# A change to a kernel

A Trainium2 kernel in raw Bass. Each change is traced through the code before it is run; then its result is given, and at the end why.

## The inputs

From the reference program:

~~~python
kernel_name = 'mk_adj_preln_d4_adj_r2_3fbf34'
~~~

The reference program's inputs, by name, type and shape:

~~~text
x: float32 [8, 1024, 64]
adj: int32 [8, 1024, 1024]
L0_gnn_W_q: float32 [64, 64]
L0_gnn_W_k: float32 [64, 64]
L0_gnn_W_v: float32 [64, 64]
L1_gnn_Wv: float32 [4, 64, 64]
L1_gnn_bv: float32 [4, 64]
L1_gnn_Wq: float32 [4, 64, 64]
L1_gnn_bq: float32 [4, 64]
L1_gnn_Wk: float32 [4, 64, 64]
L1_gnn_bk: float32 [4, 64]
L2_gnn_lin_w: float32 [64, 64]
L2_gnn_lin_b: float32 [64]
L2_gnn_W_w: float32 [64, 128]
L2_gnn_a: float32 [64, 1]
L3_gnn_W: float32 [64, 64]
L3_gnn_a: float32 [128]
L3_gnn_W_res: float32 [64, 64]
L3_gnn_gamma: float32 [64]
L3_gnn_beta: float32 [64]
~~~

## The kernel

This version passes the check below. Parts that the changes do not touch are left out, as marked.

~~~python
from contextlib import ExitStack
import concourse.bass as bass
from concourse import mybir
F32 = mybir.dt.float32
I32 = mybir.dt.int32
F16 = mybir.dt.float16
BF16 = mybir.dt.bfloat16
U8 = mybir.dt.uint8
ALU = mybir.AluOpType
ACT = mybir.ActivationFunctionType
AX = mybir.AxisListType
P = 128
BANK = 512
LN_EPS = 1e-05
MASKED = -float(2 ** 90)
SLOPE = 0.2
# ... lines 17 to 19 left out
STARTS = 1
MASK_SLOTS = 4
def wait(eng, sem, value):
    if not isinstance(value, int) or value > 0:
        eng.wait_ge(sem, value)
def hold_waits(eng, sems):
    eng.sem_inc(sems["passed"], 1)
class Shared:
    def __init__(self, nc, ctx, B, N, D):
        def sb(name, shape, dt):
            return ctx.enter_context(nc.sbuf_tensor(name, shape, dt))
        def ps(name, shape, dt):
            return ctx.enter_context(nc.psum_tensor(name, shape, dt))
        self.nc, self.B, self.N, self.D, self.NB = nc, B, N, D, N // P
        NB = self.NB
# ... lines 35 to 37 left out
        self.probs_t = sb("probs_t", [P, NB, P], F32)
        self.y = sb("y", [P, 2, NB, D], F32)
        self.centred = sb("centred", [P, NB, D], F32)
        self.square = sb("square", [P, NB, D], F32)
# ... lines 42 to 57 stand in the diff
    def block(self, b, i):
        return self.x[:, bass.ds(b, 1), i, :].rearrange("p a d -> p (a d)")
# ... lines 60 to 63 left out
def wait_for_bank(pe, s, sems, b, K, k, needs):
    if isinstance(b, int) and b == 0:
        wait(pe, sems["fill_copied"], max(k - 3, needs))
    else:
        wait(pe, sems["fill_copied"], b * K + k)
# ... lines 69 to 95 left out
def layer_norm_apply(g, s, sems, b, par, done, y_free):
# ... lines 97 to 100 left out
    s.nc.gpsimd.tensor_tensor(s.y[:, par, :, :], s.centred[:],
                              s.stat[:, 7, :].unsqueeze(2).to_broadcast([P, s.NB, s.D]),
                              ALU.mult).then_inc(sems["y_ready"], 1)
def turn_y(pe, s, par, half, bank):
    for i in range(s.NB // 2):
        last = s.nc.tensor.matmul(bank[0:s.D, i * P:(i + 1) * P], s.y[:, par, half * s.NB // 2 + i, :], s.ident[:],
                                  start=True, stop=True, skip_group_check=True)
    return last
def turn_probs(pe, s, sems, probs, u):
    pe.wait_ge(sems["probs_ready"], u + 1)
    wait(pe, sems["half0_copied"], STARTS + u)
    wait(pe, sems["half1_copied"], STARTS + u)
# ... lines 113 to 142 stand in the diff
    hold_waits(v, sems)
    s.nc.vector.tensor_tensor_reduce(out=out, in0=logits, in1=mask, scale=1.0, scalar=-3e38, op0=ALU.add,
                                     op1=ALU.max, accum_out=s.rowmax[:, slot:slot + 1])
    v.drain()
    s.nc.vector.tensor_scalar(s.negmax[:, slot:slot + 1], s.rowmax[:, slot:slot + 1], bias_scale, None,
                              ALU.mult).then_inc(sems["logits_ready"], 1)
# ... lines 149 to 160 stand in the diff
    for name in NORM_SEMS if normed else []:
        sp.sem_inc(sems[name], 2)
    for name in STARTED:
        if name in sems:
            sp.sem_inc(sems[name], STARTS)
def make_sems(nc, ctx, layer, more=()):
    return {n: ctx.enter_context(nc.semaphore(f"{layer}_{n}")) for n in UNIT_SEMS + list(more)}
def dot_layer(nc, s, layer, heads, w_dram, b_dram, adj_dram=None, x_dram=None):
    B, N, D, NB, H = s.B, s.N, s.D, s.NB, heads
    U = NB * H
    leaky = H > 1
    QK = 2 * H
    PIECES = 2
    WIDTH = s.N // PIECES
    K = 2 + PIECES * QK + H
    LOADS = 2
    AHEAD = 3
    with ExitStack() as ctx:
        def sb(name, shape, dt):
            return ctx.enter_context(nc.sbuf_tensor(f"{layer}_{name}", shape, dt))
        sems = make_sems(nc, ctx, layer, ["mask_kept0", "mask_kept1", "mask_kept2", "mask_kept3", "x_in0", "x_in1", "x_in", "relu_ready", "masked_ready", "bound_ready", "zeros_ready"]
                         + [f"adj_in{i}" for i in range(LOADS)])
        wqk = sb("wqk", [P, QK, 2, D], F32)
        wv = sb("wv", [P, H, D], F32)
        wabs = sb("wabs", [P, QK, D], F32)
        ones = sb("ones", [P, P], F32)
        bound = sb("bound", [P, 12], F32)
# ... lines 188 to 194 stand in the diff
        masked = sb("masked", [P, 2, N], F32) if leaky else None
        acc = sb("acc", [P, D], F32)
# ... lines 197 to 203 stand in the diff
        def fills_before(n):
            return min(K, n if leaky else n + n // 5)
# ... lines 206 to 208 left out
        def _(sp):
            start_sems(sp, sems, normed=adj_dram is None)
# ... lines 211 to 232 left out
                    sp.wait_ge(sems["mask_ready"], m + 1)
# ... lines 234 to 257 left out
                wait(g, sems["logits_ready"], STARTS + MASK_SLOTS * four + i + 1 - MASK_SLOTS)
                hold_waits(g, sems)
                nc.gpsimd.tensor_scalar(s.mask[:, i, :], adj32[:, i % LOADS, :], -MASKED, MASKED, ALU.mult, ALU.add
                                        ).then_inc(sems["mask_ready"], 1)
# ... lines 262 to 265 left out
                wait(g, sems["logits_ready"], STARTS + u - 1)
                nc.gpsimd.tensor_tensor(masked[:, n % 2, :], relu4[:, n % 2, :], s.mask[:, i, :], ALU.add
                                        ).then_inc(sems["masked_ready"], 1)
            def graph(b, par, last_graph):
                for n in range(U):
                    if n == 1:
                        layer_norm_centre(g, s, sems, next_norm(s, b), b + 2)
                    if n == 6:
                        layer_norm_apply(g, s, sems, next_norm(s, b), par, b + 2, b * K + 2)
                    if leaky and not (last_graph and n + 3 >= U):
                        i = ((n + 3) // H) % NB
                        mask_relu((b + (n + 3) // U) * (NB // 2) + i // 2, i % 2, n + 3, b * U + n + 3)
                    if not leaky and not (last_graph and n + AHEAD >= NB):
                        mask(b * (NB // MASK_SLOTS) + (n + AHEAD) // MASK_SLOTS, (n + AHEAD) % MASK_SLOTS)
# ... lines 280 to 296 left out
        def _(pe):
            def fill(b, par, k):
                bank = fill_bank(s, b, k)
                wait_for_bank(pe, s, sems, b, K, k, 0 if k < 2 else 2)
                if k < 2:
                    pe.wait_ge(sems["y_ready"], b + 1)
                    last = turn_y(pe, s, par, k, bank)
                elif k < 2 + PIECES * QK:
                    p, piece = divmod(k - 2, PIECES)
                    last = nc.tensor.matmul(bank[:, 0:WIDTH], wqk[:, p, :, :].rearrange("p a d -> p (a d)"),
                                            s.hT[:, piece * WIDTH:(piece + 1) * WIDTH], start=True, stop=True)
                else:
                    v = k - 2 - PIECES * QK
                    each = NB // H
                    for i in range(each):
                        j = v * each + i
                        last = nc.tensor.matmul(bank[:, i * H * D:(i + 1) * H * D], s.hT[:, j * P:(j + 1) * P],
                                                wv[:].rearrange("p h d -> p (h d)"), start=True, stop=True,
                                                skip_group_check=True)
                last.then_inc(sems["fill_ready"], 1)
            def score(b, par, n, u):
                i, h = n // H, n % H
                wait(pe, sems["logits_ready"], STARTS + u - 1)
                if n < 3:
                    pe.wait_ge(sems["fill_copied"], b * K + 2 + PIECES * QK)
# ... lines 322 to 327 left out
                last.then_inc(sems["scores_ready"], 1)
            def graph(b, par, project, last_graph):
# ... lines 330 to 337 stand in the diff
                        score(b + 1, 1 - par, n + 3 - U, u + 3)
# ... lines 339 to 354 stand in the diff
                fill(0, 0, k)
            wait(pe, sems["fill_copied"], K)
# ... lines 357 to 378 left out
            def graph(b, par, project, last_graph):
                for n in range(U):
                    u = b * U + n
                    copy_half(a, nc.scalar.copy, s, sems, 1, u)
                    if not (last_graph and n + 1 == U):
                        exponentials(a, s, sems, logits[:, (n + 1) % 2, :], probs[:, (n + 1) % 2, :],
                                     (n + 1) % 4, u + 1, exp_scale)
                    fills = steps_fills(n, project)
                    for k in fills[:1]:
                        high_part(b + 1, 1 - par, k)
                    if leaky and not (last_graph and n + 3 >= U):
                        relu(n + 3, u + 3)
                    for k in fills[1:]:
                        high_part(b + 1, 1 - par, k)
# ... lines 393 to 406 left out
        def _(v):
            def take_fill(b, par, k):
# ... lines 409 to 412 left out
                elif k < 2 + PIECES * QK:
# ... lines 414 to 420 left out
                    else:
                        last = nc.vector.tensor_tensor(kl[:, par, h, cols], bank[:, 0:WIDTH], kh[:, par, h, cols], ALU.subtract)
                else:
# ... lines 424 to 430 stand in the diff
                if leaky:
                    v.wait_ge(sems["masked_ready"], u + 1)
                    masked_max(v, s, sems, scores[n % 2], n % 4, neg_scale, logits[:, n % 2, :], masked[:, n % 2, :])
                else:
                    v.wait_ge(sems["scores_ready"], u + 1)
                    v.wait_ge(sems["mask_ready"], u + 1)
                    masked_max(v, s, sems, scores[n % 2], n % 4, neg_scale, logits[:, n % 2, :],
                               s.mask[:, n % MASK_SLOTS, :])
# ... lines 439 to 457 stand in the diff
                    nc.vector.scalar_tensor_tensor(out=leaked[:], in0=acc[:], scalar=SLOPE, in1=acc[:], op0=ALU.mult, op1=ALU.max)
                    v.drain()
                    nc.vector.scalar_tensor_tensor(out=xb, in0=leaked[:], scalar=1.0 / H, in1=xb, op0=ALU.mult, op1=ALU.add)
            def graph(b, par, project, last_graph):
                for n in range(U):
                    u = b * U + n
                    copy_half(v, nc.vector.tensor_copy, s, sems, 0, u)
                    if n > 0:
                        finish(b, n - 1, u - 1)
                    if not last_graph or n + 2 < U:
                        logit(b, (n + 2) % U, u + 2)
                    fills = steps_fills(n, project)
                    if n == 0:
# ... lines 471 to 480 stand in the diff
                v.wait_ge(sems["x_in0"], 16)
                layer_norm_mean(v, s, sems, 0, 0)
# ... lines 483 to 491 left out
            nc.vector.scalar_tensor_tensor(out=wabs[:], in0=wqk[:, :, 0, :], scalar=-1.0, in1=wqk[:, :, 0, :],
                                           op0=ALU.mult, op1=ALU.max).then_inc(sems["weights_ready"], 1)
            if adj_dram is not None:
# ... lines 495 to 501 stand in the diff
            nc.vector.tensor_scalar(bound[:, 0:2].bitcast(I32), bound[:, 2:4].bitcast(I32), EXP_BITS, None, ALU.bitwise_and)
            v.drain()
# ... lines 504 to 536 left out
def additive_layer(nc, s, lin_w, lin_b, W_w, a_w):
    B, N, D, NB = s.B, s.N, s.D, s.NB
    K = 9
# ... lines 540 to 545 left out
    with ExitStack() as ctx:
        def sb(name, shape, dt):
            return ctx.enter_context(nc.sbuf_tensor(f"l2_{name}", shape, dt))
        sems = make_sems(nc, ctx, "l2", ["vector_sets", "scalar_sets", "vector_summed", "scalar_summed", "coded", "elu_parts", "elu_exp",
                                         "raw_turned", "x_added"])
# ... lines 551 to 555 left out
        ones = sb("ones", [P, P], F32)
# ... lines 557 to 562 left out
        signs = sb("signs", [P, WIN], F32)
        signs_code = sb("signs_code", [P, 2, WIN], BF16)
# ... lines 565 to 576 stand in the diff
        flat = [t[:].rearrange("p j d -> p (j d)") for t in (low, high)]
# ... lines 578 to 582 left out
        def scalar_count(u, k):
            b, n = divmod(u, NB)
# ... lines 585 to 592 stand in the diff
        def fills_of(n, project):
            return (FILLS[n], 3) if project and n in FILLS else (0, 0)
# ... lines 595 to 603 left out
                wait(sp, sems["logits_ready"], STARTS + u - 1)
                load_mask(sp, s, sems, u, u % 2)
        @block.gpsimd
        def _(g):
            def elu_add(b):
                g.wait_ge(sems["elu_exp"], b + 1)
                nc.gpsimd.tensor_tensor(high[:], high[:], low[:], ALU.add).then_inc(sems["x_added"], 1)
                g.wait_ge(sems["x_added"], STARTS + 2 * b + 1)
                nc.gpsimd.tensor_tensor(s.graph(b), s.graph(b), high[:], ALU.add).then_inc(sems["x_added"], 1)
            for b in range(B):
                layer_norm_centre(g, s, sems, next_norm(s, b), b + 2)
                layer_norm_apply(g, s, sems, next_norm(s, b), b % 2, b + 2, b * K + 2)
# ... lines 616 to 625 stand in the diff
                    last = turn_y(pe, s, par, k, bank)
                elif k < 4:
                    last = nc.tensor.matmul(bank[0:D, :], lwT[:], s.hT[:, both[k - 2]], start=True, stop=True)
                elif k < 8:
                    lhs = (w2 if k < 6 else w1)[:].rearrange("p a d -> p (a d)")
                    last = nc.tensor.matmul(bank[:], lhs, hpT[:, both[k % 2]], start=True, stop=True)
                else:
                    for j in range(NB):
                        last = nc.tensor.matmul(bank[:, j * D:(j + 1) * D], s.hT[:, j * P:(j + 1) * P], lwT[:],
                                                start=True, stop=True, skip_group_check=True)
                last.then_inc(sems["fill_ready"], 1)
            def sum_set(par, n, u, buf, k):
# ... lines 638 to 648 left out
                else:
                    at = vector_count(u, k)
                    pe.wait_ge(sems["vector_sets"], at + 1)
                    for half in range(2):
                        for part in range(2):
                            for g in range(G):
                                last = nc.tensor.matmul(s.scores[g * ROWS:(g + 1) * ROWS, buf, half, :], signs_code[:, par, window],
# ... lines 656 to 662 stand in the diff
                for half in range(2):
                    for part in range(2):
                        nc.tensor.matmul(s.scores[:, buf, half, :], quarter[:, par, :],
                                         parts(w_code[:, par, half * BANK:(half + 1) * BANK])[:, :, part],
# ... lines 667 to 704 stand in the diff
                at = scalar_count(u, k)
                wait(a, sems["scalar_summed"], at + 1 - SCALAR_RING)
                for g in range(G):
                    column = n * PAIRS + g * SETS + k
                    last = nc.scalar.activation(scalar_ring[:, at % SCALAR_RING, g, :], w[:, par, :], ACT.Relu,
                                                bias=r[:, par, column:column + 1])
                last.then_inc(sems["scalar_sets"], 1)
            def run(b, par, n, u, buf, before=True):
                slot = 1 - buf
                a.wait_ge(sems["fill_copied"], (b + 1) * K)
                for k in range(SETS):
                    if k in ON_SCALAR[n]:
                        make_set(par, n, u, k)
                    if not before:
                        continue
                    if k == EXP:
# ... lines 721 to 727 stand in the diff
                    run(b, b % 2, n, b * NB + n, n % 2, before=(b > 0 or n > 0))
            exponentials(a, s, sems, logits[:], logits[:], 1, B * NB - 1, 1.0, buffers=1)
            copy_half(a, nc.scalar.copy, s, sems, 1, B * NB - 1)
            elu_exp(a, s, sems, low, B - 1)
        @block.vector
        def _(v):
            def take_fill(b, par, k):
                bank = fill_bank(s, b, k)
                v.wait_ge(sems["fill_ready"], b * K + k + 1)
                half = slice((k % 2) * BANK, (k % 2 + 1) * BANK)
# ... lines 738 to 743 left out
                elif k < 8:
                    pairs = slice((k % 2) * BANK // 2, (k % 2 + 1) * BANK // 2)
                    for odd in range(2):
                        rows = slice(odd * D, (odd + 1) * D)
                        last = nc.vector.tensor_scalar(r[rows, par, pairs],
# ... lines 749 to 755 stand in the diff
            def find_range(par):
# ... lines 757 to 797 left out
            def run(b, par, n, u, buf, fills, before=True, encode=False):
                first, count = fills
                for k in range(SETS):
# ... lines 801 to 812 left out
                    if encode and n == 5 and k == 7:
                        find_range(1 - par)
                        wait(v, sems["x_added"], STARTS + 2 * b)
                    if encode and (n, k) in ((5, 11), (6, 11)):
                        code_half_w(1 - par, n - 5)
                    if encode and n == 7 and k == 4:
# ... lines 819 to 836 stand in the diff
                elu_parts(v, s, sems, z[:], low, high)
            def logit(buf, u):
                v.wait_ge(sems["scalar_summed"], scalar_count(u, SETS))
                v.wait_ge(sems["vector_summed"], vector_count(u, SETS))
                v.wait_ge(sems[f"mask_in{buf}"], 16 * (u // 2) + 16)
# ... lines 842 to 851 stand in the diff
            def graph(b, par):
# ... lines 853 to 858 stand in the diff
            nc.vector.memset(hpT[D:P, :], 0.0)
            nc.vector.memset(ones[:], 1.0)
# ... lines 861 to 864 left out
            nc.vector.tensor_scalar(acol[:, 1:2], acol[:, 0:1], 0.0, 2.0, ALU.is_ge, ALU.mult).then_inc(sems["weights_ready"], 1)
# ... lines 866 to 892 left out
            code_signs(0)
# ... lines 894 to 903 stand in the diff
    B, N, D, NB = s.B, s.N, s.D, s.NB
    K = 9
    with ExitStack() as ctx:
        def sb(name, shape, dt):
            return ctx.enter_context(nc.sbuf_tensor(f"l3_{name}", shape, dt))
        sems = make_sems(nc, ctx, "l3", ["relu_ready", "base_ready", "elu_parts", "elu_exp", "elu_ready", "out_mean", "out_centred",
                                         "out_square", "out_seed", "out_scaled", "x_done", "stored"])
# ... lines 911 to 915 left out
        ones = sb("ones", [P, P], F32)
        a_dst = sb("a_dst", [P, P], F32)
        whT = sb("whT", [P, N], F32)
# ... lines 919 to 925 stand in the diff
        logits = sb("logits", [P, 2, N], F32)
        probs = sb("probs", [P, 2, N], F32)
        z = sb("z", [P, 2, NB, D], F32)
        low = sb("low", [P, NB, D], F32)
# ... lines 930 to 936 stand in the diff
        @block.sync
        def _(sp):
            start_sems(sp, sems, normed=True)
            sp.wait_ge(sems["weights_ready"], 1)
            for to, at in ((w[0:D, :], w_dram), (wres[0:D, :], w_res),
# ... lines 942 to 944 left out
                sp.dma_start(to, at).then_inc(sems["weights_in"], 16)
            def store(b):
                sp.wait_ge(sems["x_done"], STARTS + b + 1)
# ... lines 948 to 969 left out
                g.wait_ge(sems["fill_copied"], b * K + 6)
                wait(g, sems["logits_ready"], STARTS + u - 1)
# ... lines 972 to 986 left out
            def graph(b, par, project, norm, first=False):
                for n in range(NB):
                    if n + 3 < NB:
                        mask(b, par, n + 3)
                    elif project:
                        mask(b + 1, 1 - par, n + 3 - NB)
                    if n == 1 and not first:
                        out_centre(b - 1)
                    if n == 2 and norm:
                        layer_norm_centre(g, s, sems, next_norm(s, b), b + 2)
                    if n == 4 and not first:
                        out_scale(b - 1)
                    if n == 6 and norm:
                        layer_norm_apply(g, s, sems, next_norm(s, b), par, b + 2, b * K + 2)
# ... lines 1001 to 1012 left out
        def _(pe):
            def fill(b, par, k):
# ... lines 1015 to 1024 left out
                else:
                    for j in range(NB):
                        nodes = slice(j * P, (j + 1) * P)
                        if k == 6:
                            out_, lhs, rhs = bank[:, j:j + 1], whT[:, nodes], acol[:, 0:1]
                        else:
# ... lines 1031 to 1059 stand in the diff
                if k in (4, 5):
                    a.wait_ge(sems["fill_ready"], b * K + k + 1)
                    nc.scalar.activation(dst[:, par, (k % 2) * BANK:(k % 2 + 1) * BANK], fill_bank(s, b, k), ACT.Copy,
                                         scale=1.0 - SLOPE).then_inc(sems["high_ready"], 1)
            def take_relu(b, par, n):
                a.wait_ge(sems["fill_copied"], b * K + 7)
                wait(a, sems["logits_ready"], STARTS + b * NB + n - 1)
                nc.scalar.activation(relu[:, n % 2, :], dst[:, par, :], ACT.Relu, bias=src[:, par, n:n + 1]
                                     ).then_inc(sems["relu_ready"], 1)
            def graph(b, par, project, first=False):
                for n in range(NB):
                    u = b * NB + n
                    copy_half(a, nc.scalar.copy, s, sems, 0, u)
                    copy_half(a, nc.scalar.copy, s, sems, 1, u)
                    if n + 1 < NB or project:
                        exponentials(a, s, sems, logits[:, (n + 1) % 2, :], probs[:, (n + 1) % 2, :], (n + 1) % 4, u + 1, 1.0)
                    if project:
                        for k in range(fills_before(n), fills_before(n + 1)):
                            dst_fill(b + 1, 1 - par, k)
                    if n + 3 < NB:
                        take_relu(b, par, n + 3)
                    elif project:
                        take_relu(b + 1, 1 - par, n + 3 - NB)
                    if n == 0 and not first:
                        elu_exp(a, s, sems, low, b - 1)
# ... lines 1085 to 1099 left out
        def _(v):
            def take_fill(b, par, k):
                bank = fill_bank(s, b, k)
                cols = slice((k % 2) * BANK, (k % 2 + 1) * BANK)
                if k in (4, 5):
                    v.wait_ge(sems["high_ready"], b * 2 + k - 4 + 1)
                    last = nc.vector.tensor_scalar(dst_slope[:, par, cols], bank[:], SLOPE, None, ALU.mult)
                else:
                    v.wait_ge(sems["fill_ready"], b * K + k + 1)
                    if k < 2:
                        last = nc.vector.tensor_scalar(s.hT[0:D, cols], bank[0:D, :], 0.0, None, ALU.max)
                    elif k < 4:
                        last = nc.vector.tensor_copy(whT[0:D, cols], bank[0:D, :])
                    elif k == 6:
# ... lines 1114 to 1120 stand in the diff
                v.wait_ge(sems["relu_ready"], u + 1)
                wait(v, sems["probs_ready"], u - 1)
# ... lines 1123 to 1131 stand in the diff
            def out_mean(b):
                wait(v, sems["x_done"], STARTS + b)
# ... lines 1134 to 1138 left out
                nc.vector.tensor_scalar(total[:, 1, :], total[:, 0, :], 1.0 / D, None, ALU.mult).then_inc(sems["out_mean"], 1)
# ... lines 1140 to 1152 left out
                nc.vector.tensor_tensor(s.graph(b), s.graph(b), total_, ALU.add).then_inc(sems["x_done"], 1)
            def elu(b, par):
                v.drain()
                wait(v, sems["x_done"], STARTS + b)
                elu_parts(v, s, sems, z[:, par, :, :], low, high)
            def graph(b, par, project, norm, first=False):
                for n in range(NB):
                    u = b * NB + n
                    fills = list(range(fills_before(n), fills_before(n + 1))) if project else []
                    if n > 0:
                        finish(par, n - 1, u - 1)
                    elif not first:
# ... lines 1165 to 1174 stand in the diff
                    if n == 1 and not first:
# ... lines 1176 to 1179 left out
                        out_seed(b - 1)
                    if n == 6 and not first:
# ... lines 1182 to 1187 stand in the diff
            nc.vector.memset(ones[:], 1.0)
            nc.vector.memset(whT[D:P, :], 0.0).then_inc(sems["weights_ready"], 1)
            v.wait_ge(sems["weights_in"], 16 * 6)
            v.drain()
            nc.vector.tensor_scalar(a_dst[:], ones[:], acol[:, 1:2], None, ALU.mult).then_inc(sems["weights_ready"], 1)
# ... lines 1193 to 1209 left out
def gnn_stack(nc, x, adj, L0_gnn_W_q, L0_gnn_W_k, L0_gnn_W_v, L1_gnn_Wv, L1_gnn_bv, L1_gnn_Wq, L1_gnn_bq,
              L1_gnn_Wk, L1_gnn_bk, L2_gnn_lin_w, L2_gnn_lin_b, L2_gnn_W_w, L2_gnn_a, L3_gnn_W, L3_gnn_a,
              L3_gnn_W_res, L3_gnn_gamma, L3_gnn_beta, out):
    B, N, D = x.shape
    H = L1_gnn_Wq.shape[0]
# ... lines 1215 to 1223 left out
def constants(nc, s):
    with nc.semaphore("zeroed") as zeroed, nc.semaphore("ones_ready") as ones_ready, nc.Block() as block:
        @block.vector
# ... lines 1227 to 1239 stand in the diff
def kernel(**inputs):
    import numpy as np
# ... lines 1242 to 1251 left out
~~~

## The check

Each version is built for the chip and then run in the instruction-level simulator with its race detector on. The run must end, and the outputs must be finite and agree with the reference within bounds. A version can fail by a data race, a semaphore race, a deadlock, NaN or inf, wrong values, a read of memory that it has not written, or a refusal by the build. The simulator fills memory that was never written with NaN and refuses most reads of bytes that still belong to an earlier tile.

## Change 1, to the kernel above

~~~diff
--- before.py
+++ after.py
@@ -42,16 +42,13 @@
         self.hT = sb("hT", [P, N], F32)
         self.stat = sb("stat", [P, 8, NB], F32)
         self.minus_half = sb("minus_half", [P, NB], F32)
-        self.turned_out = sb("turned_out", [P, P], F32)
         self.ident = sb("ident", [P, P], F32)
-        self.add_halves = sb("add_halves", [P, D], F32)
         self.rowmax = sb("rowmax", [P, 4], F32)
         self.negmax = sb("negmax", [P, 4], F32)
-        self.rowsum = sb("rowsum", [P, 4], F32)
         self.rinv = sb("rinv", [P, 4], F32)
         self.scores = ps("scores", [P, 2, 2, BANK], F32)
         self.turned = ps("turned", [P, NB, P], F32)
-        self.outT = ps("outT", [P, BANK], F32)
+        self.out = ps("unit_out", [P, BANK], F32)
         self.fill = ps("fill", [P, BANK], F32)
     def graph(self, b):
         return self.x[:, bass.ds(b, 1), :, :].rearrange("p a t d -> p (a t) d")
@@ -113,30 +110,19 @@
     for j in range(s.NB):
         last = s.nc.tensor.transpose(s.turned[:, j, :], probs[:, j * P:(j + 1) * P], s.ident[:])
     last.then_inc(sems["turned_ready"], 1)
-def probs_times_values(pe, s, sems, values, u):
+def probs_times_values(pe, s, sems, values, u, out, buffers=2):
     pe.wait_ge(sems["half0_copied"], STARTS + u + 1)
     pe.wait_ge(sems["half1_copied"], STARTS + u + 1)
-    wait(pe, sems["out_copied"], STARTS + u)
+    wait(pe, sems["unit_done"], STARTS + u + 1 - buffers)
     for j in range(s.NB):
-        half = j % 2
-        last = s.nc.tensor.matmul(s.outT[half * s.D:(half + 1) * s.D, 0:P], values[:, j, :], s.probs_t[:, j, :],
-                                  start=(j < 2), stop=(j >= s.NB - 2))
+        last = s.nc.tensor.matmul(out[:, 0:s.D + 1], s.probs_t[:, j, :], values[:, j, :], start=(j == 0),
+                                  stop=(j == s.NB - 1), skip_group_check=True)
     last.then_inc(sems["out_ready"], 1)
-def turn_out(pe, s, sems, u, fills_done, to=None, buffers=1):
-    pe.wait_ge(sems["out_copied"], STARTS + u + 1)
-    if to is None:
-        wait(pe, sems["fill_copied"], fills_done)
-    wait(pe, sems["unit_done"], STARTS + u + 1 - buffers)
-    s.nc.tensor.matmul((s.fill if to is None else to)[:, 0:s.D], s.turned_out[:], s.add_halves[:], start=True,
-                       stop=True).then_inc(sems["out_turned"], 1)
 def copy_half(eng, copy, s, sems, half, u):
     eng.wait_ge(sems["turned_ready"], STARTS + u + 1)
     n = s.NB // 2
     copy(s.probs_t[:, half * n:(half + 1) * n, :], s.turned[:, half * n:(half + 1) * n, :]
          ).then_inc(sems[f"half{half}_copied"], 1)
-def copy_out(v, s, sems, u):
-    v.wait_ge(sems["out_ready"], u + 1)
-    s.nc.vector.tensor_copy(s.turned_out[:], s.outT[:, 0:P]).then_inc(sems["out_copied"], 1)
 def load_mask(sp, s, sems, m, slot):
     sp.dma_start(s.mask[:, slot, :], s.kept_mask(m)).then_inc(sems[f"mask_in{slot}"], 16)
 def masked_max(v, s, sems, logits, slot, bias_scale, out, mask):
@@ -149,12 +135,12 @@
 def exponentials(a, s, sems, logits, probs, slot, u, scale, buffers=2):
     a.wait_ge(sems["logits_ready"], STARTS + u + 1)
     wait(a, sems["turned_ready"], STARTS + u + 1 - buffers)
-    s.nc.scalar.activation(probs, logits, ACT.Exp, bias=s.negmax[:, slot:slot + 1], scale=scale,
-                           accum_out=s.rowsum[:, slot:slot + 1]).then_inc(sems["probs_ready"], 1)
-STARTED = ["half0_copied", "half1_copied", "out_copied", "unit_done", "turned_ready", "logits_ready", "x_added", "x_done"]
+    s.nc.scalar.activation(probs, logits, ACT.Exp, bias=s.negmax[:, slot:slot + 1], scale=scale
+                           ).then_inc(sems["probs_ready"], 1)
+STARTED = ["half0_copied", "half1_copied", "unit_done", "turned_ready", "logits_ready", "x_added", "x_done"]
 NORM_SEMS = ["mean_ready", "centred_ready", "square_ready", "seed_ready", "y_ready"]
 UNIT_SEMS = ["scores_ready", "logits_ready", "probs_ready", "turned_ready", "half0_copied", "half1_copied",
-             "out_ready", "out_copied", "out_turned", "unit_done", "mask_ready", "mask_in0", "mask_in1",
+             "out_ready", "unit_done", "mask_ready", "mask_in0", "mask_in1",
              "mean_ready", "centred_ready", "square_ready", "seed_ready", "y_ready",
              "fill_ready", "high_ready", "fill_copied", "weights_in", "weights_ready", "passed"]
 def start_sems(sp, sems, normed):
@@ -188,7 +174,7 @@
         q2 = sb("q2", [P, 2, H, N], F16)
         kh = sb("kh", [P, 2, H, N], F16)
         kl = sb("kl", [P, 2, H, N], F16)
-        values = sb("values", [P, 2, NB, H, D], F32)
+        values = sb("values", [P, 2, NB, H, D + 1], F32)
         logits = sb("logits", [P, 2, N], F32)
         probs = sb("probs", [P, 2, N], F32)
         relu4 = sb("relu4", [P, 2, N], F32) if leaky else None
@@ -197,7 +183,7 @@
         leaked = sb("leaked", [P, D], F32)
         adj32 = sb("adj32", [P, 2, N], I32) if adj_dram is not None else None
         exp_scale, neg_scale = bound[:, 6:7], bound[:, 7:8]
-        unit_out = s.outT[:, P:P + D]
+        unit_out = [s.out[:, i * P:i * P + D + 1] for i in range(2)]
         scores = [s.scores[:, i, :, :].rearrange("p a b -> p (a b)") for i in range(2)]
         WEIGHT_LOADS = 5 * (2 if b_dram else 1)
         block = ctx.enter_context(nc.Block())
@@ -330,8 +316,6 @@
                 for n in range(U):
                     u = b * U + n
                     turn_probs(pe, s, sems, probs[:, n % 2, :], u)
-                    if n > 0:
-                        turn_out(pe, s, sems, u - 1, 0, unit_out)
                     if n + 3 < U:
                         score(b, par, n + 3, u + 3)
                     elif not last_graph:
@@ -339,16 +323,14 @@
                     fills = steps_fills(n, project)
                     for k in fills[:1]:
                         fill(b + 1, 1 - par, k)
-                    wait(pe, sems["unit_done"], STARTS + u)
                     if n == 0:
                         pe.wait_ge(sems["fill_copied"], (b + 1) * K)
-                    probs_times_values(pe, s, sems, values[:, par, :, n % H, :], u)
+                    probs_times_values(pe, s, sems, values[:, par, :, n % H, :], u, unit_out[n % 2])
                     for k in fills[1:]:
                         fill(b + 1, 1 - par, k)
-                turn_out(pe, s, sems, b * U + U - 1, 0, unit_out)
             pe.wait_ge(sems["weights_ready"], 1)
             for p in range(2):
-                nc.tensor.matmul(s.outT[:, p * H * D:(p + 1) * H * D], ones[:], wabs[:, p::2, :], start=True, stop=True,
+                nc.tensor.matmul(s.out[:, p * H * D:(p + 1) * H * D], ones[:], wabs[:, p::2, :], start=True, stop=True,
                                  skip_group_check=True).then_inc(sems["bound_ready"], 1)
             pe.wait_ge(sems["weights_ready"], 2)
             for k in range(K):
@@ -424,7 +406,8 @@
                     v.wait_ge(sems["fill_ready"], b * K + k + 1)
                     each = NB // H
                     at = (k - 2 - PIECES * QK) * each
-                    last = nc.vector.tensor_copy(values[:, par, at:at + each, :, :].rearrange("p j h d -> p (j h d)"), bank[:])
+                    last = nc.vector.tensor_copy(values[:, par, at:at + each, :, 0:D],
+                                                 bank[:].rearrange("p (j h d) -> p j h d", j=each, h=H))
                 last.then_inc(sems["fill_copied"], 1)
             def logit(b, n, u):
                 wait(v, sems["probs_ready"], u - 1)
@@ -439,19 +422,20 @@
             def finish(b, n, u):
                 i, h = n // H, n % H
                 slot = n % 4
-                nc.vector.reciprocal(s.rinv[:, slot:slot + 1], s.rowsum[:, slot:slot + 1])
-                v.drain()
-                v.wait_ge(sems["out_turned"], u + 1)
+                unit = unit_out[n % 2]
+                v.wait_ge(sems["out_ready"], u + 1)
+                nc.vector.reciprocal(s.rinv[:, slot:slot + 1], unit[:, D:D + 1])
+                v.drain()
                 xb = s.block(b, i)
                 if not leaky:
-                    nc.vector.scalar_tensor_tensor(out=xb, in0=unit_out[:, 0:D], scalar=s.rinv[:, slot:slot + 1], in1=xb,
+                    nc.vector.scalar_tensor_tensor(out=xb, in0=unit[:, 0:D], scalar=s.rinv[:, slot:slot + 1], in1=xb,
                                                    op0=ALU.mult, op1=ALU.add).then_inc(sems["unit_done"], 1)
                     return
                 if h == 0:
-                    nc.vector.tensor_scalar(acc[:], unit_out[:, 0:D], s.rinv[:, slot:slot + 1], None, ALU.mult
+                    nc.vector.tensor_scalar(acc[:], unit[:, 0:D], s.rinv[:, slot:slot + 1], None, ALU.mult
                                             ).then_inc(sems["unit_done"], 1)
                 else:
-                    nc.vector.scalar_tensor_tensor(out=acc[:], in0=unit_out[:, 0:D], scalar=s.rinv[:, slot:slot + 1],
+                    nc.vector.scalar_tensor_tensor(out=acc[:], in0=unit[:, 0:D], scalar=s.rinv[:, slot:slot + 1],
                                                    in1=acc[:], op0=ALU.mult, op1=ALU.add).then_inc(sems["unit_done"], 1)
                 if h == H - 1:
                     v.drain()
@@ -471,10 +455,12 @@
                         layer_norm_mean(v, s, sems, next_norm(s, b), b + 2)
                     if n == 2:
                         layer_norm_scale(v, s, sems, next_norm(s, b), b + 2)
-                    copy_out(v, s, sems, u)
                     for k in fills:
                         take_fill(b + 1, 1 - par, k)
                 finish(b, U - 1, b * U + U - 1)
+            for par in range(2):
+                for j in range(NB):
+                    nc.vector.memset(values[:, par, j, :, D:D + 1], 1.0)
             nc.vector.memset(wqk[D:P, :, :, :], 0.0)
             nc.vector.memset(wv[D:P, :, :], 0.0).then_inc(sems["zeros_ready"], 1)
             if adj_dram is not None:
@@ -495,7 +481,7 @@
                 layer_norm_scale(v, s, sems, 0, 0)
             v.wait_ge(sems["bound_ready"], 2)
             for p in range(2):
-                nc.vector.tensor_reduce(bound[:, p:p + 1], s.outT[:, p * H * D:(p + 1) * H * D], AX.X, ALU.max)
+                nc.vector.tensor_reduce(bound[:, p:p + 1], s.out[:, p * H * D:(p + 1) * H * D], AX.X, ALU.max)
             v.drain()
             nc.vector.tensor_scalar(bound[:, 2:4], bound[:, 0:2], 1e-20, None, ALU.max)
             v.drain()
@@ -565,12 +551,13 @@
         quarter = sb("quarter", [P, 2, P], BF16)
         vector_ring = sb("vector_ring", [P, VECTOR_RING, G, N], F32)
         scalar_ring = sb("scalar_ring", [P, SCALAR_RING, G, N], F32)
-        values = sb("values", [P, 2, NB, D], F32)
+        values = sb("values", [P, 2, NB, D + 1], F32)
         logits = sb("logits", [P, N], F32)
         z = sb("z", [P, NB, D], F32)
         low = sb("low", [P, NB, D], F32)
         high = sb("high", [P, NB, D], F32)
         scores = [s.scores[:, i, :, :].rearrange("p a b -> p (a b)") for i in range(2)]
+        unit_out = [s.out[:, i * P:i * P + D + 1] for i in range(2)]
         block = ctx.enter_context(nc.Block())
         def parts(t):
             return t.bitcast(F16).rearrange("p (n two) -> p n two", two=2)
@@ -585,8 +572,8 @@
             return b * SCALAR_BEFORE[NB] + SCALAR_BEFORE[n] + sum(j in ON_SCALAR[n] for j in range(k))
         def vector_count(u, k):
             return u * SETS + k - scalar_count(u, k)
-        MAX, EXP, TURN, COPY, MULTIPLY, COPY_OUT = 3, 6, 7, 10, 11, 14
-        TURN_OUT, FINISH = 0, 1
+        MAX, EXP, TURN, COPY, MULTIPLY, FINISH = 3, 6, 7, 10, 11, 15
+        BATCH, ELU = 1, 4
         FILL_AT = {3: 0, 7: 1, 11: 2}
         TAKE_AT = {k + 3: i for k, i in FILL_AT.items()}
         FILLS = {1: 0, 2: 3, 3: 6}
@@ -616,10 +603,9 @@
                 elu_add(b)
         @block.tensor
         def _(pe):
-            def fill(b, par, k, units):
+            def fill(b, par, k):
                 bank = fill_bank(s, b, k)
                 wait_for_bank(pe, s, sems, b, K, k, 0 if k < 2 else 4 if 4 <= k < 8 else 2)
-                wait(pe, sems["unit_done"], STARTS + units)
                 both = [slice(h * BANK, (h + 1) * BANK) for h in range(2)]
                 if k < 2:
                     pe.wait_ge(sems["y_ready"], b + 1)
@@ -656,7 +642,7 @@
                                                         parts(vector_ring[:, at % VECTOR_RING, g, halves[half]])[:, :, part],
                                                         start=False, stop=(k == SETS - 1 and part == 1), skip_group_check=True)
                     last.then_inc(sems["vector_summed"], 1)
-            def run(b, par, n, u, buf, fills, issued, before=True):
+            def run(b, par, n, u, buf, fills, before=True):
                 first, count = fills
                 wait(pe, sems["logits_ready"], STARTS + u - 1)
                 pe.wait_ge(sems["coded"], b + 1)
@@ -667,38 +653,31 @@
                                          start=(part == 0), stop=False, skip_group_check=True)
                 for k in range(SETS):
                     sum_set(par, n, u, buf, k)
-                    if k == TURN_OUT and u > 1:
-                        turn_out(pe, s, sems, u - 2, issued)
                     if k in FILL_AT and FILL_AT[k] < count:
-                        fill(b + 1, 1 - par, first + FILL_AT[k], u - 1)
-                        issued += 1
+                        fill(b + 1, 1 - par, first + FILL_AT[k])
                     if not before:
                         continue
                     prev = par if n > 0 else 1 - par
                     if k == TURN:
                         turn_probs(pe, s, sems, logits, u - 1)
                     if k == MULTIPLY:
-                        probs_times_values(pe, s, sems, values[:, prev, :, :], u - 1)
-                return issued
+                        probs_times_values(pe, s, sems, values[:, prev, :, :], u - 1, unit_out[1 - buf])
             def graph(b, par):
-                done = (b + 1) * K if b > 0 else K
                 for n in range(NB):
                     project = b + 1 < B
-                    done = run(b, par, n, b * NB + n, n % 2, fills_of(n, project), done, before=(b > 0 or n > 0))
+                    run(b, par, n, b * NB + n, n % 2, fills_of(n, project), before=(b > 0 or n > 0))
             pe.wait_ge(sems["weights_ready"], 2)
             for i in range(3):
                 last = nc.tensor.transpose(s.fill[0:D, i * D:(i + 1) * D], raw[:, i, :], s.ident[0:D, 0:D])
             last.then_inc(sems["raw_turned"], 1)
             pe.wait_ge(sems["weights_ready"], 3)
             for k in range(K):
-                fill(0, 0, k, 0)
+                fill(0, 0, k)
             for b in range(B):
                 graph(b, b % 2)
             last = B * NB - 1
-            turn_out(pe, s, sems, last - 1, B * K)
             turn_probs(pe, s, sems, logits, last)
-            probs_times_values(pe, s, sems, values[:, 1, :, :], last)
-            turn_out(pe, s, sems, last, B * K)
+            probs_times_values(pe, s, sems, values[:, 1, :, :], last, unit_out[1])
         @block.scalar
         def _(a):
             def make_set(par, n, u, k):
@@ -721,7 +700,7 @@
                         exponentials(a, s, sems, logits[:], logits[:], slot, u - 1, 1.0, buffers=1)
                     if k == COPY:
                         copy_half(a, nc.scalar.copy, s, sems, 1, u - 1)
-                    if k == FINISH + 3 and n == 1 and b > 0:
+                    if k == ELU and n == 1 and b > 0:
                         elu_exp(a, s, sems, low, b - 1)
             for b in range(B):
                 for n in range(NB):
@@ -749,7 +728,7 @@
                                                        bank[rows, :].rearrange("p (n two) -> p n two", two=2)[:, :, odd],
                                                        acol[rows, 2:3], None, ALU.mult)
                 else:
-                    last = nc.vector.tensor_copy(values[:, par, :, :].rearrange("p j d -> p (j d)"), bank[:])
+                    last = nc.vector.tensor_copy(values[:, par, :, 0:D], bank[:].rearrange("p (j d) -> p j d", j=NB))
                 last.then_inc(sems["fill_copied"], 1)
             def extremes(i, part, t):
                 nc.vector.tensor_reduce(rng[:, 2 * i + part:2 * i + part + 1], t, AX.X, (ALU.max, ALU.min)[part])
@@ -819,18 +798,16 @@
                         code(r[:, 1 - par, :], r_code[:, 1 - par, :], rng[:, 10:11])
                     if encode and n == 7 and k == 11:
                         code_signs(1 - par)
-                    if k == FINISH and u > 1:
-                        finish((n - 2) % NB, buf, u - 2)
-                        if n == 1:
-                            batch_end(b - 1)
+                    if k == BATCH and n == 1 and b > 0:
+                        batch_end(b - 1)
                     if not before:
                         continue
                     if k == MAX:
                         logit(1 - buf, u - 1)
                     if k == COPY:
                         copy_half(v, nc.vector.tensor_copy, s, sems, 0, u - 1)
-                    if k == COPY_OUT:
-                        copy_out(v, s, sems, u - 1)
+                    if k == FINISH:
+                        finish((n - 1) % NB, 1 - buf, u - 1)
             def batch_end(b):
                 v.drain()
                 wait(v, sems["x_added"], STARTS + 2 * b)
@@ -842,10 +819,10 @@
                 wait(v, sems["turned_ready"], STARTS + u)
                 masked_max(v, s, sems, scores[buf], buf, -1.0, logits[:], s.mask[:, buf, :])
             def finish(n, slot, u):
-                nc.vector.reciprocal(s.rinv[:, slot:slot + 1], s.rowsum[:, slot:slot + 1])
-                v.drain()
-                v.wait_ge(sems["out_turned"], u + 1)
-                nc.vector.tensor_scalar(z[:, bass.ds(n, 1), :].rearrange("p a d -> p (a d)"), s.fill[:, 0:D],
+                v.wait_ge(sems["out_ready"], u + 1)
+                nc.vector.reciprocal(s.rinv[:, slot:slot + 1], unit_out[slot][:, D:D + 1])
+                v.drain()
+                nc.vector.tensor_scalar(z[:, bass.ds(n, 1), :].rearrange("p a d -> p (a d)"), unit_out[slot][:, 0:D],
                                         s.rinv[:, slot:slot + 1], None, ALU.mult).then_inc(sems["unit_done"], 1)
             def u_before(b, n):
                 return b > 0 or n > 0
@@ -853,6 +830,7 @@
                 for n in range(NB):
                     project = b + 1 < B
                     run(b, par, n, b * NB + n, n % 2, fills_of(n, project), before=u_before(b, n), encode=project)
+            nc.vector.memset(values[:, :, :, D:D + 1], 1.0)
             nc.vector.memset(lwT[D:P, :], 0.0)
             nc.vector.memset(w1[D:P, :, :], 0.0)
             nc.vector.memset(w2[D:P, :, :], 0.0)
@@ -894,10 +872,8 @@
             for b in range(B):
                 graph(b, b % 2)
             u = B * NB - 1
-            finish(NB - 2, 0, u - 1)
             logit(1, u)
             copy_half(v, nc.vector.tensor_copy, s, sems, 0, u)
-            copy_out(v, s, sems, u)
             finish(NB - 1, 1, u)
             batch_end(B - 1)
 def gat_layer(nc, s, w_dram, a_dram, w_res, gamma_dram, beta_dram, out):
@@ -919,7 +895,7 @@
         dst = sb("dst", [P, 2, N], F32)
         dst_slope = sb("dst_slope", [P, 2, N], F32)
         src = sb("src", [P, 2, NB], F32)
-        values = sb("values", [P, 2, NB, D], F32)
+        values = sb("values", [P, 2, NB, D + 1], F32)
         residual = sb("residual", [P, 2, NB, D], F32)
         relu = sb("relu", [P, 2, N], F32)
         base = sb("base", [P, 2, N], F32)
@@ -930,7 +906,7 @@
         high = sb("high", [P, NB, D], F32)
         work = sb("work", [P, 4, NB, D], F32)
         total = sb("total", [P, 8, NB], F32)
-        unit_out = [s.scores[:, 1, i, :] for i in range(2)]
+        unit_out = [s.out[:, i * P:i * P + D + 1] for i in range(2)]
         block = ctx.enter_context(nc.Block())
         def fills_before(n):
             return min(K, (3 * n + 1) // 2)
@@ -1031,29 +1007,26 @@
                             out_, lhs, rhs = bank[:, j * D:(j + 1) * D], s.hT[:, nodes], (w if k == 7 else wres)[:]
                         last = nc.tensor.matmul(out_, lhs, rhs, start=True, stop=True, skip_group_check=True)
                 last.then_inc(sems["fill_ready"], 1)
-            def graph(b, par, project, first=False):
+            def graph(b, par, project):
                 for n in range(NB):
                     u = b * NB + n
                     fills = list(range(fills_before(n), fills_before(n + 1))) if project else []
                     turn_probs(pe, s, sems, probs[:, n % 2, :], u)
-                    if not (first and n == 0):
-                        turn_out(pe, s, sems, u - 1, 0, unit_out[(n - 1) % 2], buffers=2)
                     for k in fills[:1]:
                         fill(b + 1, 1 - par, k)
-                    probs_times_values(pe, s, sems, values[:, par, :, :], u)
+                    probs_times_values(pe, s, sems, values[:, par, :, :], u, unit_out[n % 2])
                     for k in fills[1:]:
                         fill(b + 1, 1 - par, k)
             pe.wait_ge(sems["weights_ready"], 2)
             for k in range(K):
                 fill(0, 0, k)
-            graph(0, 0, True, first=True)
+            graph(0, 0, True)
             with pe.Fori(0, (B - 4) // 2) as t:
                 for i in (1, 2):
                     graph(2 * t + i, i % 2, True)
             graph(B - 3, 1, True)
             graph(B - 2, 0, True)
             graph(B - 1, 1, False)
-            turn_out(pe, s, sems, B * NB - 1, 0, unit_out[1], buffers=2)
         @block.scalar
         def _(a):
             def dst_fill(b, par, k):
@@ -1114,7 +1087,7 @@
                         last = nc.vector.tensor_scalar(src[:, par, :], bank[:, 0:NB], 1.0 - SLOPE, None, ALU.mult)
                     else:
                         to = values if k == 7 else residual
-                        last = nc.vector.tensor_copy(to[:, par, :, :].rearrange("p j d -> p (j d)"), bank[:])
+                        last = nc.vector.tensor_copy(to[:, par, :, 0:D], bank[:].rearrange("p (j d) -> p j d", j=NB))
                 last.then_inc(sems["fill_copied"], 1)
             def logit(n, u):
                 v.wait_ge(sems["base_ready"], u + 1)
@@ -1123,9 +1096,9 @@
                 masked_max(v, s, sems, relu[:, n % 2, :], n % 4, -1.0, logits[:, n % 2, :], base[:, n % 2, :])
             def finish(par, n, u):
                 slot = n % 4
-                nc.vector.reciprocal(s.rinv[:, slot:slot + 1], s.rowsum[:, slot:slot + 1])
-                v.drain()
-                v.wait_ge(sems["out_turned"], u + 1)
+                v.wait_ge(sems["out_ready"], u + 1)
+                nc.vector.reciprocal(s.rinv[:, slot:slot + 1], unit_out[n % 2][:, D:D + 1])
+                v.drain()
                 nc.vector.scalar_tensor_tensor(out=z[:, par, n, :], in0=unit_out[n % 2][:, 0:D], scalar=s.rinv[:, slot:slot + 1],
                                                in1=residual[:, par, n, :], op0=ALU.mult, op1=ALU.add
                                                ).then_inc(sems["unit_done"], 1)
@@ -1165,10 +1138,7 @@
                         finish(1 - par, NB - 1, u - 1)
                     if n + 2 < NB or project:
                         logit((n + 2) % NB, u + 2)
-                    for k in fills[:1]:
-                        take_fill(b + 1, 1 - par, k)
-                    copy_out(v, s, sems, u)
-                    for k in fills[1:]:
+                    for k in fills:
                         take_fill(b + 1, 1 - par, k)
                     if n == 0 and not first:
                         elu(b - 1, 1 - par)
@@ -1182,6 +1152,7 @@
                         out_add(b - 1)
                     if n == 4 and norm:
                         layer_norm_scale(v, s, sems, next_norm(s, b), b + 2)
+            nc.vector.memset(values[:, :, :, D:D + 1], 1.0)
             nc.vector.memset(w[D:P, :], 0.0)
             nc.vector.memset(wres[D:P, :], 0.0)
             nc.vector.memset(acol[:], 0.0)
@@ -1227,13 +1198,11 @@
         def _(v):
             nc.vector.memset(s.minus_half[:], -0.5)
             nc.vector.memset(s.ident[:], 0.0).then_inc(zeroed, 1)
-            v.wait_ge(ones_ready, 2)
-            nc.vector.tensor_tensor(s.add_halves[:], s.ident[:, 0:s.D], s.ident[:, s.D:2 * s.D], ALU.add)
         @block.gpsimd
         def _(g):
             g.wait_ge(zeroed, 1)
             nc.gpsimd.affine_select(out=s.ident[:], in_=s.ident[:], compare_op=ALU.not_equal, fill=1.0, base=0,
-                                    pattern=[[-1, P]], channel_multiplier=1).then_inc(ones_ready, 2)
+                                    pattern=[[-1, P]], channel_multiplier=1).then_inc(ones_ready, 1)
 _INS = ["x", "adj", "L0_gnn_W_q", "L0_gnn_W_k", "L0_gnn_W_v", "L1_gnn_Wv", "L1_gnn_bv", "L1_gnn_Wq", "L1_gnn_bq",
         "L1_gnn_Wk", "L1_gnn_bk", "L2_gnn_lin_w", "L2_gnn_lin_b", "L2_gnn_W_w", "L2_gnn_a", "L3_gnn_W", "L3_gnn_a",
         "L3_gnn_W_res", "L3_gnn_gamma", "L3_gnn_beta"]
~~~

### Trace

1. The hunks, in order.
- Shared: drops `turned_out`, `add_halves`, `rowsum`; PSUM `outT` becomes `out`, still [P, BANK] fp32, one 2 KiB bank.
- `probs_times_values`: operands swapped, output `out[:, 0:D+1]`, waits on `unit_done` with `buffers=2`; `turn_out` and `copy_out` removed.
- `exponentials`: no `accum_out`; `out_copied`, `out_turned` leave the semaphore lists.
- `dot_layer`: `values` gains column D; `unit_out` becomes two slices of `s.out`; PE loses `turn_out` and `wait(unit_done, STARTS + u)`; `take_fill` writes `0:D`; `finish` reads `unit[:, D:D+1]` after `out_ready`; memset of the ones column; bound code renamed to `s.out`.
- `additive_layer`: same `values` and `unit_out`; FINISH moves to k = 15, BATCH = 1, ELU = 4; `fill` loses its `unit_done` wait; tail shortened.
- `gat_layer`: `unit_out` moves from the two banks `s.scores[:, 1, i, :]` to `s.out`; `buffers=2` stays.
- `constants`: `add_halves` and its wait go; `ones_ready` gains 1.

2. Shapes. `s.scores[:, i]` flattened is 2·512 columns, so N = 1024 and NB = 8. The copy `bank[:]` as `j=NB` blocks of D gives 8·D = 512, D = 64. The new matmul has lhsT `probs_t[:, j, :]` [128 keys, 128 queries] and rhs `values[:, j, :]` [128 keys, 65], giving [128, 65] fp32, within one bank. Column 64 sums the probabilities, and so equals the old `rowsum`. `start=(j == 0)` opens each group, and groups are issued one after another, so the arithmetic matches.

3. Where do the two buffers lie? `s.out[:, i*P : i*P + D + 1]` gives columns 0..64 (bytes 0..259) and 128..192 (bytes 512..771) of a tensor of 2048 bytes per partition. Both cover partitions 0..127, so both sit in the same bank and the same four quadrants. The Trainium skill, "PSUM — Partial Sum Buffer", states that a TensorE write and a VectorE read of one bank × quadrant at once collide even at disjoint columns, and that guarding must go by bank rather than by address.

4. Does the remaining wait keep PE and VectorE apart on that bank in `dot_layer`? PE before unit u: `wait(pe, sems["unit_done"], STARTS + u + 1 - buffers)`, which is `unit_done >= u`. The semaphore starts at 1 and `finish(k)` raises it to k + 2.
- u = 0: value 0, no wait.
- u = 1: `>= 1`, met by the start increment; `finish(0)` is not required.
- u = 5: `>= 5`, meaning `finish(3)` done; `finish(4)` is not required.
- last u: only `finish(u - 2)`.
This protects the same slice against overwriting. The removed line `wait(pe, sems["unit_done"], STARTS + u)` was the one demanding `finish(u - 1)`, and that read of `unit_out = s.outT[:, P:P + D]` was from this very bank.

5. Does another wait imply `finish(u - 1)`? VectorE's trip n runs `copy_half(v, ..., 0, u)`, then `finish(b, n - 1, u - 1)`, then `logit`. With u = 1: the copy raises `half0_copied` to 3; PE needs `half0_copied >= 3`, `half1_copied >= 3`, `unit_done >= 1`. `fills[:1]` on PE waits on `fill_copied` values from earlier trips and `y_ready`; the `n == 0` wait on `fill_copied` is also met by earlier trips. None of these follows `finish(0)` in VectorE's stream. VectorE meanwhile passes `out_ready >= 1` (unit 0, already done) and reads `unit[:, 64:65]` and `unit[:, 0:64]` from slice 0, while PE writes slice 1 with eight matmuls. Both start right after the same `copy_half`. Nothing orders them: a bank conflict on `s.out`, first at u = 1 of the first `dot_layer`, and on every later unit.

6. `gat_layer`. The old code also used `buffers=2`, but its slices `s.scores[:, 1, 0, :]` and `s.scores[:, 1, 1, :]` were separate banks of 512 columns. Now `probs_times_values(u)` waits on ScalarE's two `copy_half` and `finish(u - 2)`, while VectorE's trip n begins with `finish(par, n - 1, u - 1)`. The same unordered pair appears here, later in the run.

7. `additive_layer`. `finish(u - 1)` sits at k = 15 of run u, after `out_ready >= u`. PE's next write, unit u at k = 11 of run u + 1, waits `half0_copied >= u + 2`, raised by VectorE at k = 10 of run u + 1, behind that `finish` in its queue. The tail has `logit`, `copy_half`, `finish(NB - 1, 1, u)` in the same order. Slot check: `1 - buf` for unit u - 1 equals (u - 1) % 2 on both engines, and the last unit 8B - 1 uses slot 1. `batch_end(b - 1)` at n = 1, k = 1 follows `finish` of block 7 at n = 0, k = 15. ELU = 4 equals the old FINISH + 3. The dropped `unit_done` wait in `fill` guarded `s.fill[:, 0:D]`, which `finish` no longer reads. This layer is ordered. The value of SETS is left out; the old COPY_OUT = 14 and per-row count suggest 16 but do not print it.

8. The ones column: is it written before PE reads it? In `dot_layer` the memsets come first on VectorE, before `zeros_ready`, and each writes [P, H, 1]. The first read follows `fill_copied >= K`, raised by much later VectorE instructions with drains between. In the other layers the memsets precede the `weights_ready` increments. `take_fill` writes only `0:D`, so the ones survive. In `gat_layer`, `residual[:, par, :, 0:D]` is the whole of its last dimension, a legal slice.

9. Operands. `reciprocal` takes one fp32 PSUM input into SBUF; `scalar_tensor_tensor` has one PSUM tensor input and an SBUF pointer scalar, with `v.drain()` between the write of `rinv` and its use. The strided copy has at most three free dimensions. SBUF grows by 2·8·H·4 bytes per `values` and loses the 512-byte `turned_out` among others, so space is no concern.

10. Bound matmuls into `s.out`: VectorE's reduces follow `bound_ready >= 2` and precede its `take_fill` calls, and PE reaches the first unit only after `wait(pe, sems["fill_copied"], K)`. Ordered.

11. `constants`. `ones_ready` now has an increment and no printed waiter. `s.ident` is next read in another Block; the code at the Block boundary is not printed, so this is left open.

12. Deadlock? PE's `probs_times_values(u)` needs `finish(u - 2)`, which needs `out_ready >= u - 1`, raised earlier by PE. Every removed semaphore lost both its increments and its waits in the printed lines. No cycle forms.

13. Weighing. Shapes, counts and values hold, and same-address reuse is guarded. The fault is in steps 3 to 5: VectorE's read of one slice of `s.out` and TensorE's write of the other share a bank with no semaphore between them, on every schedule, from unit 1 of the first layer; step 6 repeats it. The forecast is a data race in the form of a PSUM bank conflict. A pass would need the detector to judge by address only.

Verdict before the run: it fails with a data race (chance of passing: 17 in 100).

### Result

The version failed with a data race.

~~~text
PsumBankConflict: PSUM bank conflict (core 0): PE WRITE(unit_out) and the earlier DVE READ(unit_out) both use PSUM bank 6, partitions 0-31, and nothing orders them: the earlier instruction is DVE instruction #67 and engine PE is only synchronized with DVE instructions through #66.
Prior Instruction I-2160 : DVE Reciprocal wait:S[l0_out_ready]>=R[DVE_tmp_2126] out=[dt.float32@rinv_set:[[4, 128], [1, 1]]] in=[dt.float32@unit_out_set+64:[[512, 128], [1, 1]]] 
Current Instruction I-800 :  PE Matmult wait:S[l0_unit_done]>=R[PE_tmp_725] out=[dt.float32@unit_out_set+128:[[512, 128], [1, 65]]] in=[dt.float32@l0_values_set:[[1040, 128], [1, 65]], dt.float32@probs_t_set:[[1024, 128], [1, 128]]] start_tensor_calc=True stop_tensor_calc=False tile_size=(128, 128) tile_position=(0, 0) 
~~~

## Trying a fix

Steps 4 and 5 found this fault: Reciprocal #67 reads `unit_out_set+64` in bank 6 while the Matmult of the next unit writes `+128`, under `l0_unit_done` alone. A repair must make PE wait for `finish(u - 1)`. All eight PSUM banks are allocated, so the shared default `buffers=2` is corrected, covering step 6 too.

~~~diff
--- before.py
+++ after.py
@@ -111,5 +111,5 @@
         last = s.nc.tensor.transpose(s.turned[:, j, :], probs[:, j * P:(j + 1) * P], s.ident[:])
     last.then_inc(sems["turned_ready"], 1)
-def probs_times_values(pe, s, sems, values, u, out, buffers=2):
+def probs_times_values(pe, s, sems, values, u, out, buffers=1):
     pe.wait_ge(sems["half0_copied"], STARTS + u + 1)
     pe.wait_ge(sems["half1_copied"], STARTS + u + 1)
~~~

Before unit u PE now waits for `unit_done >= STARTS + u`, so both reads of unit u - 1 from bank 6 are over, in all three layers. At u = 0 the start increment meets it. `finish(u - 1)` needs only the `out_ready` that PE raised one unit earlier, so no cycle forms. The default serves every call. The remaining risk is a second fault hidden by the first, in left-out lines or at the Block boundary after `constants`. Chance of passing: 84 in 100.

The patched version passed the check.

The passing run confirms the one-line patch in the simulator; the patched version was not run on a chip. The patch cures the fault and gives up the overlap of TensorE's multiply with the previous `finish`. "A repair must make PE wait" is too strong for `gat_layer`: its old banks `s.scores[:, 1, i, :]` would serve instead. "needs only the `out_ready`" omits `copy_half`, which precedes `finish(u - 1)` in `dot_layer`. "Under `l0_unit_done` alone" leaves out PE's waits on `half0_copied` and `half1_copied`; neither follows the Reciprocal, so they do not order the pair. No run tested one layer alone.

## Why change 1 failed

The deciding rule is in the Trainium skill, "PSUM — Partial Sum Buffer": two engines on one bank × quadrant at the same time collide even at disjoint columns. In the original kernel the removed `wait(pe, sems["unit_done"], STARTS + u)` ordered this pair in `dot_layer`, and separate banks protected `gat_layer`. A chip would be harmed as well whenever the two accesses overlap in time: that page states that they raise `PSUM_COLLISION` and that colliding reads mostly return wrong data.

The trace in hindsight. Steps 3 to 5 decided it. One clause of step 5 is false: the conflict does not arise "on every later unit". At n = 0 of a later `dot_layer` graph, `finish(b, U - 1, b * U + U - 1)` closes the previous graph and so precedes the `copy_half` that PE waits for, which orders that pair. The message also confirms the 65-column output and, by the strides 1024 = 8·128 and 1040 = 2·8·1·65, NB = 8, H = 1 in this layer and D = 64. It does not print the unit, so "u = 1" stays likely. Step 7 rested on the unprinted SETS, step 8 on `take_fill` calls in left-out lines, and step 11 left the Block boundary open. The patched version keeps FINISH = 15, the memsets and the `ones_ready` line and passes, so in the simulator these three places hold. The pass does not test step 7's ordering by `copy_half` alone, since `additive_layer` now waits for `finish(u - 1)` directly too. The failing run stopped in the first layer, so step 6's second fault was never shown by a message; the printed lines bear it out.

To carry over. When a change double-buffers a matmul output inside PSUM, check whether the two buffers share a bank × quadrant. If they do, the TensorE write must also be ordered against the read of the other buffer, by its own wait or by one that already implies it, and not only against the read of its own.
